# A change to a kernel

A Trainium2 kernel in raw Bass. Each change is traced through the code before it is run; then its result is given, and at the end why.

## The inputs

From the reference program:

~~~python
kernel_name = 'mk_cond_seq_d2_seqx_r8_58cd03'
~~~

The reference program's inputs, by name, type and shape:

~~~text
x: float32 [2, 512, 128]
cond_1024: float32 [2, 128]
L0_cond_ln1_g: float32 [128]
L0_cond_ln1_b: float32 [128]
L0_cond_ln2_g: float32 [128]
L0_cond_ln2_b: float32 [128]
L0_cond_ada_w: float32 [128, 768]
L0_cond_ada_b: float32 [768]
L0_cond_grid_wq: float32 [128, 128]
L0_cond_grid_wk: float32 [128, 128]
L0_cond_grid_wv: float32 [128, 128]
L0_cond_grid_wo: float32 [128, 128]
L0_cond_reg_wq: float32 [128, 128]
L0_cond_reg_wk: float32 [128, 128]
L0_cond_reg_wv: float32 [128, 128]
L0_cond_reg_wo: float32 [128, 128]
L0_cond_ent_wq: float32 [128, 128]
L0_cond_ent_wk: float32 [128, 128]
L0_cond_ent_wv: float32 [128, 128]
L0_cond_ent_wo: float32 [128, 128]
L0_cond_sem_wq: float32 [128, 128]
L0_cond_sem_wk: float32 [128, 128]
L0_cond_sem_wv: float32 [128, 128]
L0_cond_sem_wo: float32 [128, 128]
L0_cond_fus_wg: float32 [512, 4]
L0_cond_fus_bg: float32 [4]
L0_cond_fus_wo: float32 [128, 128]
L0_cond_ffn_w1: float32 [128, 512]
L0_cond_ffn_w2: float32 [512, 128]
L0_cond_ffn_w3: float32 [128, 512]
L1_cond_norm_g: float32 [128]
L1_cond_norm_b: float32 [128]
L1_cond_Wq: float32 [128, 128]
L1_cond_bq: float32 [128]
L1_cond_Wk: float32 [128, 128]
L1_cond_bk: float32 [128]
L1_cond_Wv: float32 [128, 128]
L1_cond_bv: float32 [128]
L1_cond_emb_W: float32 [128, 256]
L1_cond_emb_b: float32 [256]
L1_cond_sn_g: float32 [128]
L1_cond_sn_b: float32 [128]
L1_cond_out_W: float32 [128, 128]
L1_cond_out_b: float32 [128]
~~~

## The kernel

This version passes the check below. Parts that the changes do not touch are left out, as marked.

~~~python
from contextlib import ExitStack
import concourse.bass as bass
from concourse import mybir
F32 = mybir.dt.float32
BF16 = mybir.dt.bfloat16
ALU = mybir.AluOpType
ACT = mybir.ActivationFunctionType
AX = mybir.AxisListType
P = 128
B, S, D = 2, 512, 128
T = B * S
NT = T // P
QT = S // P
H, DH = 16, 8
G = 4
NG = H // G
F = 512
FT = F // P
SCALE = 1.0 / DH ** 0.5
TERMS = 6
DATA = TERMS * DH
MROW = 64
OUTS = 16 * 2 * 3
LOADS = 16 * (2 + 1)
ROWS = MROW + 3 * G
STEPS = 2 * B * NG
VW = 32
WARM = 20
LOOPED = STEPS // 4 - 1
C_GAIN, C_BIAS, C_NG, C_NB, C_BK, C_COND, C_ADA, C_END = 0, 3, 6, 7, 8, 9, 11, 17
A_W, A_GW, A_ID, A_HM, A_LM, A_END = 17, 17 + 768, 17 + 1024, 17 + 1152, 17 + 1280, 17 + 1304
R_G, R_BQ, R_BV, R_OB, R_COND, R_FB, R_END = 0, 256, 384, 512, 640, 896, 900
W_WO, W_FWO, W_FWG, W_W1, W_W3, W_W2, W_QV, W_K, W_OUT, W_END = (
    0, 512, 640, 656, 1168, 1680, 2192, 2448, 2576, 2704)
T_AT = (8, 11, 18, 22)
def program(nc, x, pk_a, pk_b, pk_c, rows, cst_bf, stk_c, stk_o, out):
    ctx = ExitStack()
    with ctx:
        def sb(name, shape, dt=F32):
            return ctx.enter_context(nc.sbuf_tensor(name, shape, dt))
        def sem(name):
            return ctx.enter_context(nc.semaphore(name))
        qk_dram = [[nc.dram_tensor(f"qk_{t}{s}", [B * NG, G, DH, TERMS, S], BF16).ap() for s in "kq"] for t in "gs"]
        x_sb = sb("x_sb", [P, NT, D])
        pa = sb("pa", [P, A_END])
        wb = sb("wb", [P, 1536])
        wc = sb("wc", [P, W_END])
        rw = sb("rw", [P, R_END])
        cb = sb("cb", [P, 2 * P], BF16)
# ... lines 50 to 98 left out
        kx = kvf[:, 8448:9472].rearrange("p (b s) -> p b s", b=B)
        u_sb = a_buf.rearrange("p n g s -> p (n g s)").rearrange("p (f b s) -> p f b s", f=FT, b=B)
        kt_sb = prod[:, 0:1024].rearrange("p (t d) -> p t d", t=NT)
        qT_sb = prod[:, 1024:2048].rearrange("p (b s) -> p b s", b=B)
# ... lines 103 to 114 left out
        OUT_BANKS = ((0, 1, 4), (2, 3, 6), (0, 1, 4), (0, 1, 7))
        OW = D + 4
        LAST = ((0, 1, 7), (2, 3, 4))
        ps = ctx.enter_context(nc.psum_tensor("ps", [P, 8, 512], F32))
        def bank(i):
            return ps[:, i, :]
        names = """warm_in warmed x0_in x1_in pa_in wqk_in wb_in wo_in wc_in rw_in cst_in grid0_out sem0_out grid1_out sem1_out kv_moved out_done
# ... lines 122 to 125 left out
          woT woT_sb fold_mm fold_sb oT oT_sb p_mm logits gate_exp x1_step
          var2 rstd2 xh2_ready xT2 nx2 h_mm h_tanh h_v u_ready y_mm x2_done
          var3 rstd3 xh3_ready xT3 nx3 qv_mm k_mm q_max qv_ready q_exp k_max k_exp kt_mm kt_sb ctx_mm ctx_sb qT qT_sb
          yl_mm var4 rstd4 xh4_ready xT4 h4 h4_tanh u4 z_mm o_ready gb_ready""".split()
        sm = {n: sem(n) for n in names}
# ... lines 131 to 133 left out
        def chainer(eng, s):
            count = [0]
            def link(ins):
                count[0] += 1
                ins.then_inc(s, 1)
                eng.wait_ge(s, count[0])
            return link
# ... lines 141 to 143 left out
        def _(sp):
# ... lines 145 to 154 left out
            sp.dma_start(cb[:, :], cst_bf).then_inc(sm["cst_in"], 16)
            sp.dma_start(wc[:, 0:W_W1], pk_c[:, 0:W_W1]).then_inc(sm["wo_in"], 16)
            sp.dma_start(wc[:, W_W1:W_END], pk_c[:, W_W1:W_END]).then_inc(sm["wc_in"], 16)
            def parts_out(i):
                b, n = i // 4, i % 4
                ty, side = n // 2, n % 2
                dst = qk_dram[ty][side].rearrange("(b g) h d j q -> b (g h d) j q", b=B)[b]
                runs = ((5, 1, 0), (3, 2, 0), (0, 3, 0)) if side else ((0, 3, 0), (3, 2, 1), (5, 1, 2))
                for k, (j0, c, first) in enumerate(runs):
                    sp.wait_ge(sm[f"part{k + 1}"], i + 1)
                    src = parts_mem[:, n, first:first + (c if side else 1), b, :]
                    sp.dma_start(dst[:, j0:j0 + c, :], src if side else src.broadcast_to([P, c, S])) \
                        .then_inc(qk_out[ty][b], 16)
            def load(u, bg):
                for side in range(2):
                    src = qk_dram[u % 2][side].rearrange("n h d j q -> n (d j) h q")
                    sp.dma_start(stk[0:DATA, u, side, :, :], src[bass.ds(bg, 1)].rearrange("o r h q -> (o r) h q")) \
                        .then_inc(load_done[u], 16)
                sp.dma_start(stk[MROW:ROWS, u, 1, :, :].rearrange("r h q -> r (h q)"), stk_o[:, G * S:2 * G * S]) \
                    .then_inc(load_done[u], 16)
            def max_rows(step, u):
                sp.wait_ge(sm["mt_evac"], step + 1)
                sp.dma_start(stk[MROW:ROWS, u, 1, :, :],
                             mrow[:, u % 2, :].unsqueeze(1).broadcast_to([3 * G, G, S])).then_inc(m_done[u], 16)
            def neighbours():
                sp.wait_ge(sm["tok_act"], 3 * NT)
                for slot, to, at, edge, tile_to, tile_at in ((0, 1, 0, 0, 1, 0), (2, 0, 1, P - 1, 0, 1)):
                    far = P - 1 - edge
                    end = (NT - 1) * (edge > 0)
                    for dst, src in ((kv[to:to + P - 1, slot], kv[at:at + P - 1, 1]),
                                     (kv[edge:edge + 1, slot, :, tile_to:tile_to + NT - 1],
                                      kv[far:far + 1, 1, :, tile_at:tile_at + NT - 1]),
                                     (kv[edge:edge + 1, slot, :, end], kv[edge:edge + 1, 1, :, end])):
                        sp.dma_start(dst, src).then_inc(sm["kv_moved"], 16)
# ... lines 189 to 204 left out
            def steps(it, last):
                for u in range(4):
                    n = 4 * it + u
                    if not (last and u == 3):
                        max_rows(n + 1, (u + 1) % 4)
                    if not last:
                        sp.wait_ge(sm["a_free"], 2 + 4 * (n + 1))
                        load(u, 2 * (it + 1) + u // 2)
# ... lines 213 to 221 left out
        def _(gp):
            link = chainer(gp, sm["gp_chain"])
            link(gp.memset(mhalf[:, :], -0.5))
            def inv_std(k, eps, t0, t1, var, ready):
                gp.wait_ge(*var)
                link(gp.tensor_scalar(rstd[:, k, t0:t1], mv[:, k, t0:t1, 1], eps, None, ALU.add))
                gp.tensor_tensor(rstd[:, k, t0:t1], rstd[:, k, t0:t1], mhalf[:, t0:t1], ALU.pow).then_inc(ready, 1)
# ... lines 229 to 235 left out
            def spread_v(u, bg):
                gp.tensor_copy(vb[:, u, :, :, 0:DH].rearrange("p k h (o c) -> p o k h c", o=1),
                               vc[:, u % 2, bass.ds(bg, 1)].rearrange("p o k (h c) -> p o k h c", h=G)).then_inc(v_done[u], 1)
# ... lines 239 to 283 left out
            for b in range(B):
                inv_std(2, 1e-5, QT * b, QT * (b + 1), (sm["var3"], b + 1), sm["rstd3"])
                t = slice(QT * b, QT * (b + 1))
                gp.wait_ge(sm["x2_done"], b + 1)
                gp.tensor_tensor(xgb[:, t, :], x_sb[:, t, :], cgb[:, b:b + 1, :].broadcast_to([P, QT, D]), ALU.add) \
                    .then_inc(sm["gb_ready"], 1)
            for b in range(B):
                inv_std(3, 1e-5, QT * b, QT * (b + 1), (sm["var4"], b + 1), sm["rstd4"])
        def max_evac(act, step, par):
            act.wait_ge(sm["mt_ready"], step + 1)
            act.activation(mrow[:, par, :], bank(7)[0:3 * G, 0:S // 2].bitcast(BF16), ACT.Copy).then_inc(sm["mt_evac"], 1)
        @block.scalar
        def _(act):
# ... lines 297 to 339 left out
            def o_evac(n):
                act.wait_ge(sm["a_free"], 4 * n + 2)
                act.wait_ge(sm["ot_ready"], n + 1)
                act.activation(oev[:, :], bank(6), ACT.Copy).then_inc(sm["o_evac"], 1)
            def steps(it, last):
                for u in range(4):
                    n = 4 * it + u
                    for kt in range(QT):
                        act.wait_ge(sm["a_free"], 4 * n + kt + 1)
                        for p in range(2):
                            act.wait_ge(sm["st_ready"], 8 * n + 2 * kt + p + 1)
                            act.activation(a_buf[:, kt % 2, 2 * p:2 * p + 2, :], ps[:, 2 + 2 * p:4 + 2 * p, :], ACT.Exp) \
                                .then_inc(sm["st_free"], 1)
                            if kt == 0 and p == 1:
                                o_evac(n)
                            if kt == 2 and p == 0 and not (last and u == 3):
                                max_evac(act, n + 1, (u + 1) % 2)
                        if last and u == 0 and kt == 1:
                            act.wait_ge(sm["loc_soft"], 1)
                            act.activation(ls[:, :], ls[:, :], ACT.Exp).then_inc(sm["loc_exp"], 1)
            def gate_exp(k):
                act.wait_ge(sm["logits"], k + 1)
                act.activation(gate[:, k], gate[:, k], ACT.Exp).then_inc(sm["gate_exp"], 1)
# ... lines 363 to 369 left out
            def nx2(b):
                act.wait_ge(sm["xT2"], b + 1)
                act.activation(nT[:, b, :], bank((5, 0)[b]), ACT.Identity, scale=ga[:, 1, b:b + 1],
                               bias=ba[:, 1, b:b + 1]).then_inc(sm["nx2"], 1)
            def h_tanh(b, f):
                n = FT * b + f
                act.wait_ge(sm["h_mm"], n + 1)
                if n >= 2:
                    act.wait_ge(sm["h_v"], n - 1)
                act.activation(th[:, n % 2], bank(2 + 2 * (n % 2)), ACT.Tanh, scale=0.5).then_inc(sm["h_tanh"], 1)
            def nx3(b):
                act.wait_ge(sm["xT3"], b + 1)
                act.activation(nT[:, b, :], bank(LAST[b][0]), ACT.Identity, scale=pa[:, C_NG:C_NG + 1],
                               bias=pa[:, C_NB:C_NB + 1]).then_inc(sm["nx3"], 1)
            def k_exp(b):
                act.wait_ge(sm["k_max"], b + 1)
                act.activation(kx[:, b, :], bank(LAST[b][2]), ACT.Exp, bias=ksm[:, b, 2:3],
                               accum_out=ksm[:, b, 3:4]).then_inc(sm["k_exp"], 1)
            def q_exp(b):
                act.wait_ge(sm["q_max"], b + 1)
                qb = q_sb[:, QT * b:QT * (b + 1), :]
                act.activation(qb, qb, ACT.Exp).then_inc(sm["q_exp"], 1)
            def k_copy(b):
                act.wait_ge(sm["kt_mm"], b + 1)
                act.activation(kt_sb[:, QT * b:QT * (b + 1), :], bank(LAST[b][2]).rearrange("p (t d) -> p t d", t=QT),
                               ACT.Copy).then_inc(sm["kt_sb"], 1)
            def q_copy(b):
                act.wait_ge(sm["qT"], b + 1)
                act.activation(qT_sb[:, b, :], bank(LAST[b][0]), ACT.Copy).then_inc(sm["qT_sb"], 1)
            def h4(b):
                act.wait_ge(sm["xT4"], b + 1)
                act.activation(hT[:, b, :], bank(LAST[b][0]), ACT.Identity, scale=ga[:, 2, b:b + 1],
                               bias=ba[:, 2, b:b + 1]).then_inc(sm["h4"], 1)
                act.wait_ge(sm["h4"], b + 1)
                act.activation(t4[:, b, :], hT[:, b, :], ACT.Tanh, scale=0.5).then_inc(sm["h4_tanh"], 1)
            def o_copy(t):
                act.wait_ge(sm["oT"], t + 1)
                act.activation(oT_sb[:, t % QT], bank(5 + t % 2 * 2).rearrange("p (i c) -> p i c", i=4), ACT.Copy) \
                    .then_inc(sm["oT_sb"], 1)
# ... lines 409 to 439 left out
        def _(dve):
            link = chainer(dve, sm["dve_chain"])
            def stats(k, t, src):
                link(dve.bn_stats(bst[:, t, :], src))
                return dve.bn_aggr(mv[:, k, t, :], bst[:, t, :])
            def normalise(k, t, dst, src):
                return dve.tensor_scalar(dst, src, mv[:, k, t, 0:1], rstd[:, k, t:t + 1], ALU.subtract, ALU.mult)
# ... lines 447 to 493 left out
            def row_max(step, r, par):
                dve.wait_ge(sm["s_ready"], 16 * step + r + 1)
                dve.tensor_reduce(mneg[:, par, r:r + 1], bank(r % 2), AX.X, ALU.max, negate=True) \
                    .then_inc(sm["s_max"], 1)
# ... lines 498 to 514 left out
            def o_inv(n):
                t7 = bank(7).rearrange("p (n c) -> p n c", c=VW)
                dve.wait_ge(sm["ot_ready"], n + 2)
                dve.reciprocal(orec[:, :].unsqueeze(2), t7[:, :, DH:DH + 1]).then_inc(sm["o_rec"], 1)
            def o_norm(n, ty, slot):
                t4d = bank(7).rearrange("p (q h c) -> p q h c", q=QT, c=VW)
                dve.wait_ge(sm["o_rec"], n + 1)
                dst = o_sb[:, ty, :, bass.ds(slot, 1), :].rearrange("p q o (h d) -> p q (o h) d", d=DH)
                inv = orec[:, :].rearrange("p (q h) -> p q h", q=QT).unsqueeze(3).broadcast_to([P, QT, G, DH])
                dve.tensor_tensor(dst, t4d[:, :, :, 0:DH], inv, ALU.mult).then_inc(sm["o_norm"], 1)
            def fold():
                dve.wait_ge(sm["fold_mm"], 1)
                for i, n, bk in ((0, 3, 6), (3, 1, 7)):
                    src = bank(bk)[:, 0:n * (D + 4)].rearrange("p (i c) -> p i c", i=n)
                    for b in range(B):
                        dve.tensor_tensor(wop[:, b, i:i + n, 0:D], src[:, :, 0:D],
                                          gr[:, b:b + 1, 0:D].broadcast_to([P, n, D]), ALU.mult)
                    ins = dve.tensor_copy(wop[:, :, i:i + n, D:D + 4],
                                          src[:, :, D:D + 4].unsqueeze(1).broadcast_to([P, B, n, 4]))
                ins.then_inc(sm["fold_sb"], 1)
                dve.wait_ge(sm["fold_sb"], 1)
                dve.memset(bank(6), 1.0).then_inc(sm["primed"], 1)
            for step in range(2):
                for r in range(4 * G):
                    row_max(step, r, step)
                    if step == 1 and r < 5:
                        split(0, 0, r)
                    if step == 0 and r == 8:
                        fold()
            def steps(it, last):
                for u in range(4):
                    n = 4 * it + u
                    ahead = not (last and u >= 2)
                    for kt in range(QT):
                        for r in range(4 * kt, 4 * kt + 4):
                            if ahead:
                                row_max(n + 2, r, u % 2)
                            if r < 5 and not (last and u == 3):
                                split(n + 1, (u + 1) % 2, r)
                            if r == 4:
                                o_inv(n)
                            if r == 5:
                                o_norm(n, (u + 1) % 2, 2 * it + (u + 1) // 2)
                            if last and 16 * (u - 2) + r in T_AT:
                                t = T_AT.index(16 * (u - 2) + r)
                                dve.wait_ge(sm["oT"], t + 1)
                                dve.tensor_copy(oT_sb[:, t], bank(t % 2).rearrange("p (i c) -> p i c", i=4)) \
                                    .then_inc(sm["oT_sb"], 1)
                            if last and (u, r) in ((0, 11), (0, 15), (1, 3), (1, 7)):
                                c = NT * H // 4 * (2 * u + (r % 8 == 7 or r == 15))
                                dve.wait_ge(sm["loc_sum"], 1)
                                dve.reciprocal(lsm[:, :, c:c + NT * H // 4], lsm[:, :, c:c + NT * H // 4]) \
                                    .then_inc(sm["loc_inv"], 1)
            def gate_logits(k):
                g, g3 = gate[:, k], gate_3[:, k]
                b0, _, b3 = OUT_BANKS[k]
                dve.wait_ge(sm["p_mm"], 2 * (k + 1))
                first3 = ps[:, b0:b0 + 2, 0:3 * OW].rearrange("p j (i c) -> p j c i", i=3)
                fourth = bank(b3)[:, 0:2 * OW].rearrange("p (j c) -> p j c", j=2)
                dve.tensor_reduce(g, first3[:, :, D:OW, :], AX.X, ALU.add)
                link(dve.tensor_tensor(g3, fourth[:, :, D:OW], rw[:, R_FB:R_FB + 4].unsqueeze(1).broadcast_to([P, 2, 4]),
                                       ALU.add))
                link(dve.tensor_tensor(g, g, g3, ALU.add))
                link(dve.tensor_reduce(gate_r[:, k, 0], g, AX.X, ALU.max))
                dve.tensor_tensor(g, g, gate_r[:, k, 0].unsqueeze(2).broadcast_to([P, 2, 4]), ALU.subtract) \
                    .then_inc(sm["logits"], 1)
            def x1_pair(k):
                g = gate[:, k]
                dve.wait_ge(sm["gate_exp"], k + 1)
                link(dve.tensor_reduce(gate_r[:, k, 1], g, AX.X, ALU.add))
                link(dve.reciprocal(gate_r[:, k, 1], gate_r[:, k, 1]))
                link(dve.tensor_tensor(g, g, gate_r[:, k, 1].unsqueeze(2).broadcast_to([P, 2, 4]), ALU.mult))
                for m in range(8):
                    j, i = m % 2, m // 2
                    t = 2 * k + j
                    if m >= 2:
                        dve.wait_ge(sm["x1_step"], 8 * k + m - 1)
                    src = bank(OUT_BANKS[k][j])[:, OW * i:OW * i + D] if i < 3 else \
                        bank(OUT_BANKS[k][2])[:, OW * j:OW * j + D]
                    dve.scalar_tensor_tensor(x_sb[:, t, :], src, g[:, j, i:i + 1], x_sb[:, t, :], ALU.mult, ALU.add) \
                        .then_inc(sm["x1_step"], 1)
            def norm_stats(k, b, src, ready, done=0):
                for t in range(done, QT):
                    ins = dve.bn_stats(bst[:, QT * b + t, :], src[:, t, :])
                link(ins)
                for t in range(QT):
                    ins = dve.bn_aggr(mv[:, k, QT * b + t, :], bst[:, QT * b + t, :])
                ins.then_inc(ready, 1)
            def xhat(k, b, src, var, inv, ready):
                dve.wait_ge(inv, b + 1)
                dve.wait_ge(var, b + 1)
                for t in range(QT):
                    normalise(k, QT * b + t, xh[:, QT * b + t, :], src[:, t, :]).then_inc(ready, 1)
            def tiles(b):
                return x_sb[:, QT * b:QT * (b + 1), :]
            def early_stats2(b):
                dve.wait_ge(sm["x1_step"], 16 * b + 8)
                for t in range(2):
                    dve.bn_stats(bst[:, QT * b + t, :], tiles(b)[:, t, :])
            def stats2(b):
                dve.wait_ge(sm["x1_step"], 16 * (b + 1))
                norm_stats(1, b, tiles(b), sm["var2"], done=2)
            def xh2(b):
                xhat(1, b, tiles(b), sm["var2"], sm["rstd2"], sm["xh2_ready"])
            with dve.Fori(0, LOOPED) as it:
                steps(it, False)
            l5 = ls[:, :].rearrange("p (n c) -> p n c", n=5)
            dve.wait_ge(sm["loc_scores"], 1)
            link(dve.tensor_tensor(lsm[:, :, :], l5[:, 0:4:3, :], l5[:, 1:5:3, :], ALU.max))
            dve.tensor_tensor(lsm[:, 0, :], lsm[:, 0, :], l5[:, 2, :], ALU.max).then_inc(sm["loc_max"], 1)
            steps(LOOPED, True)
            def ffn(b, f):
                n = FT * b + f
                dve.wait_ge(sm["h_tanh"], n + 1)
                dve.scalar_tensor_tensor(hv[:, n % 2], th[:, n % 2], 1.0, bank(2 + 2 * (n % 2)), ALU.add, ALU.mult) \
                    .then_inc(sm["h_v"], 1)
                dve.wait_ge(sm["h_v"], n + 1)
                dve.tensor_tensor(u_sb[:, f, b, :], hv[:, n % 2], bank(3 + 2 * (n % 2)), ALU.mult).then_inc(sm["u_ready"], 1)
            def x2(b):
                dve.wait_ge(sm["y_mm"], b + 1)
                hb = xh[:, QT * b:QT * (b + 1), :]
                link(dve.tensor_tensor(hb, bank(6).rearrange("p (t d) -> p t d", t=QT),
                                       gr[:, b:b + 1, D:2 * D].broadcast_to([P, QT, D]), ALU.mult))
                dve.tensor_tensor(tiles(b), tiles(b), hb, ALU.add).then_inc(sm["x2_done"], 1)
                dve.wait_ge(sm["x2_done"], b + 1)
                norm_stats(2, b, tiles(b), sm["var3"])
            def xh3(b):
                xhat(2, b, tiles(b), sm["var3"], sm["rstd3"], sm["xh3_ready"])
            def k_max(b):
                k = ksm[:, b, :]
                dve.wait_ge(sm["k_mm"], b + 1)
                link(dve.tensor_reduce(k[:, 0:1], bank(LAST[b][2]), AX.X, ALU.max))
                link(dve.tensor_tensor(k[:, 1:2], k[:, 0:1], pa[:, C_BK:C_BK + 1], ALU.add))
                dve.tensor_tensor(k[:, 2:3], pa[:, C_BK:C_BK + 1], k[:, 1:2], ALU.subtract).then_inc(sm["k_max"], 1)
            def heads(b):
                return q_sb[:, QT * b:QT * (b + 1), :].rearrange("p t (h d) -> p (t h) d", d=DH)
            def q_max(b):
                dve.wait_ge(sm["qv_mm"], b + 1)
                x0 = LAST[b][0]
                qv = ps[:, x0:x0 + 2, :].rearrange("p n (t c) -> p (n t) c", t=2)
                link(dve.tensor_tensor(q_sb[:, QT * b:QT * (b + 1), :], qv[:, :, 0:D],
                                       rw[:, R_BQ:R_BQ + P].unsqueeze(1).broadcast_to([P, QT, D]), ALU.add))
                link(dve.tensor_reduce(qmx[:, b, :], heads(b), AX.X, ALU.max))
                dve.tensor_tensor(heads(b), heads(b), qmx[:, b, :].unsqueeze(2).broadcast_to([P, QT * H, DH]), ALU.subtract) \
                    .then_inc(sm["q_max"], 1)
                dve.tensor_tensor(v_sb[:, QT * b:QT * (b + 1), :], qv[:, :, D:2 * D],
                                  rw[:, R_BV:R_BV + P].unsqueeze(1).broadcast_to([P, QT, D]), ALU.add) \
                    .then_inc(sm["qv_ready"], 1)
            def q_sums(b):
                dve.wait_ge(sm["q_exp"], b + 1)
                link(dve.tensor_reduce(qsm[:, b, :], heads(b), AX.X, ALU.add))
                link(dve.reciprocal(qsm[:, b, :], qsm[:, b, :]))
            def context(b):
                dve.wait_ge(sm["k_exp"], b + 1)
                link(dve.reciprocal(ksm[:, b, 4:5], ksm[:, b, 3:4]))
                dve.wait_ge(sm["ctx_mm"], b + 1)
                dve.scalar_tensor_tensor(ctx_sb[:, b, :], bank(LAST[b][1])[:, 0:D], ksm[:, b, 4:5], hmask, ALU.mult, ALU.mult) \
                    .then_inc(sm["ctx_sb"], 1)
            def stats4(b):
                dve.wait_ge(sm["yl_mm"], b + 1)
                yb = xh[:, QT * b:QT * (b + 1), :]
                link(dve.tensor_tensor(yb.rearrange("p t (h d) -> p (t h) d", d=DH),
                                       bank(LAST[b][2]).rearrange("p (g d) -> p g d", d=DH),
                                       qsm[:, b, :].unsqueeze(2).broadcast_to([P, QT * H, DH]), ALU.mult))
                norm_stats(3, b, yb, sm["var4"])
            def xh4(b):
                xhat(3, b, xh[:, QT * b:QT * (b + 1), :], sm["var4"], sm["rstd4"], sm["xh4_ready"])
            def silu4(b):
                dve.wait_ge(sm["h4_tanh"], b + 1)
                dve.scalar_tensor_tensor(t4[:, b, :], t4[:, b, :], 1.0, hT[:, b, :], ALU.add, ALU.mult) \
                    .then_inc(sm["u4"], 1)
            def result(b):
                dve.wait_ge(sm["z_mm"], b + 1)
                dve.wait_ge(sm["gb_ready"], b + 1)
                hb = xh[:, QT * b:QT * (b + 1), :]
                link(dve.tensor_tensor(hb, bank(LAST[b][1]).rearrange("p (t d) -> p t d", t=QT),
                                       cgh[:, b:b + 1, :].broadcast_to([P, QT, D]), ALU.mult))
                dve.tensor_tensor(tiles(b), hb, xgb[:, QT * b:QT * (b + 1), :], ALU.add).then_inc(sm["o_ready"], 1)
            gate_logits(0)
            o_inv(STEPS)
            o_norm(STEPS, 1, B * NG)
            x1_pair(0)
            gate_logits(1)
            early_stats2(0)
            x1_pair(1)
            stats2(0)
            gate_logits(2)
            xh2(0)
            x1_pair(2)
            early_stats2(1)
            ffn(0, 0)
            gate_logits(3)
            x1_pair(3)
            ffn(0, 1)
            ffn(0, 2)
            stats2(1)
            ffn(0, 3)
            xh2(1)
            x2(0)
            ffn(1, 0)
            ffn(1, 1)
            xh3(0)
            ffn(1, 2)
            k_max(0)
            q_max(0)
            ffn(1, 3)
            q_sums(0)
            x2(1)
            context(0)
            xh3(1)
            stats4(0)
            k_max(1)
            xh4(0)
            q_max(1)
            silu4(0)
            q_sums(1)
            result(0)
            context(1)
            stats4(1)
            xh4(1)
            silu4(1)
            result(1)
        def ffn_out(pe, b, at):
            pe.wait_ge(sm["u_ready"], FT * (b + 1))
            if b > 0:
                pe.wait_ge(sm["x2_done"], b)
            for t in at:
                for f in range(FT):
                    ins = pe.matmul(bank(6)[:, P * t:P * (t + 1)], u_sb[:, f, b, P * t:P * (t + 1)],
                                    wc[:, W_W2 + P * f:W_W2 + P * (f + 1)], start=f == 0, stop=f == FT - 1)
            if at[-1] == QT - 1:
                ins.then_inc(sm["y_mm"], 1)
        @block.tensor
        def _(pe):
            pe.sem_inc(sm["ot_ready"], 1)
            pe.sem_inc(sm["a_free"], 2)
            pe.wait_ge(sm["warm_in"], 1)
            for _ in range(WARM):
                ins = pe.matmul(bank(0), parts_mem[:, 0, 0, 0, 0:P], parts_mem[:, 0, 0, 0, :], start=True, stop=True)
            ins.then_inc(sm["warmed"], 1)
            pe.wait_ge(sm["pa_in"], 16)
            pe.wait_ge(sm["silb_ready"], 1)
            for j in range(6):
                ins = pe.matmul(bank(2)[:, 2 * j:2 * j + 2], pa[:, A_W + P * j:A_W + P * (j + 1)], sil[:, 2, :],
                                start=True, stop=True)
            ins.then_inc(sm["ada_mm"], 1)
            def transposes(bk, src, dst, ready, base):
                for t in range(QT):
                    pe.wait_ge(ready, base + t + 1)
                    ins = pe.transpose(bank(bk)[:, P * t:P * (t + 1)], src[:, base + t, :], ident)
                ins.then_inc(dst, 1)
            for b in range(B):
                transposes(b, xh1, sm["xT1"], sm["xh1_ready"], QT * b)
            for b in range(B):
                ins = pe.matmul(bank(3)[:, 256 * b:256 * (b + 1)], silb[:, b, :], pa[:, A_GW:A_GW + 256],
                                start=True, stop=True)
            ins.then_inc(sm["gr_mm"], 1)
            def qk_product(i):
                b, n = i // 4, i % 4
                pe.wait_ge(sm["nx_ready"], b + 1)
                if i >= 4:
                    pe.wait_ge(sm["resid1"], i - 3)
                pe.matmul(bank(4 + n), wb[:, P * n:P * (n + 1)], nxb[:, b, :], start=True, stop=True).then_inc(sm["qk_mm"], 1)
            def token_product(j, halves=(0, 1)):
                dst = bank(2 + j % 4)
                if halves[0] == 0:
                    if j == 0:
                        pe.wait_ge(sm["ga_ready"], 1)
                    elif j == 1:
                        pe.wait_ge(sm["gr_ready"], 1)
                    elif j < 4:
                        pe.wait_ge(sm["resid1"], 3 + j)
                    else:
                        done = j - 3
                        pe.wait_ge(sm["tok_act"], 2 * min(done, NT) + max(done - NT, 0))
                b, q = j % NT // QT, j % QT
                side, c = (nxb, 512 * (1 + j // NT)) if j < 2 * NT else (nxs, 1280)
                for half in halves:
                    ins = pe.matmul(dst[:, 256 * half:256 * (half + 1)], side[:, b, P * q:P * (q + 1)],
                                    wb[:, c + 256 * half:c + 256 * (half + 1)], start=True, stop=True)
                if halves[-1] == 1 or j >= 2 * NT:
                    ins.then_inc(sm["tok_mm"], 1)
            def token_unit(k):
                if k < 24:
                    token_product(4 + k // 2, (k % 2,))
                else:
                    token_product(k - 8, (0,))
            pe.wait_ge(sm["wqk_in"], 16)
            for i in range(6):
                qk_product(i)
            pe.wait_ge(sm["wb_in"], 16)
            for j in range(2):
                token_product(j)
                qk_product(6 + j)
            for j in range(2, 4):
                token_product(j)
            def wo_transposes():
                pe.wait_ge(sm["wo_in"], 16)
                for i in range(4):
                    ins = pe.transpose(bank(7)[:, P * i:P * (i + 1)], wc[:, W_WO + P * i:W_WO + P * (i + 1)], ident)
                ins.then_inc(sm["woT"], 1)
            def fold():
                pe.wait_ge(sm["woT_sb"], 1)
                for i in range(4):
                    dst = bank(6 + i // 3)[:, (D + 4) * (i % 3):(D + 4) * (i % 3 + 1)]
                    pe.matmul(dst[:, 0:D], woT_sb[:, i, :], wc[:, W_FWO:W_FWO + D], start=True, stop=True)
                    ins = pe.matmul(dst[:, D:D + 4], woT_sb[:, i, :], wc[:, W_FWG + 4 * i:W_FWG + 4 * (i + 1)],
                                    start=True, stop=True)
                ins.then_inc(sm["fold_mm"], 1)
            def score(u, r, step):
                h, q = r // QT, r % QT
                dst = bank(r % 2)
                if step is not None:
                    pe.wait_ge(sm["s_max"], 16 * step + r - 1)
                ins = pe.matmul(dst, stk[:, u, 1, h, P * q:P * (q + 1)], stk[:, u, 0, h, :], start=True, stop=u % 2 == 1)
                if u % 2 == 0:
                    ins = pe.matmul(dst[:, P * q:P * (q + 1)], ident_b, diag_b, start=False, stop=True)
                ins.then_inc(sm["s_ready"], 1)
            def score_t(u, kt, h, step):
                if h % 2 == 0:
                    pe.wait_ge(sm["st_free"], 8 * step + 2 * kt + h // 2 + 1)
                dst = bank(2 + h)
                ins = pe.matmul(dst, stk[:, u, 0, h, P * kt:P * (kt + 1)], stk[:, u, 1, h, :], start=True, stop=u % 2 == 1)
                if u % 2 == 0:
                    ins = pe.matmul(dst[:, P * kt:P * (kt + 1)], ident_b, diag_b, start=False, stop=True)
                if h % 2 == 1:
                    ins.then_inc(sm["st_ready"], 1)
            def weighted(u, kt, step, half):
                if half == 0:
                    pe.wait_ge(sm["st_free"], 2 + 8 * step + 2 * kt + 2)
                    if kt == 0:
                        pe.wait_ge(sm["o_evac"], step + 1)
                q = slice(S // 2 * half, S // 2 * (half + 1))
                for h in range(G):
                    ins = pe.matmul(bank(6)[VW * h:VW * (h + 1), q], vb[:, u, kt, h, :],
                                    a_buf[:, kt % 2, h, q], start=kt == 0 and half == 0, stop=kt == QT - 1 and half == 1)
                if half == 1:
                    ins.then_inc(sm["a_free"], 1)
            def o_back(n):
                pe.wait_ge(sm["mt_evac"], n + 1)
                pe.wait_ge(sm["o_evac"], n + 1)
                for q in range(QT):
                    ins = pe.transpose(bank(7)[:, P * q:P * (q + 1)], oev[:, P * q:P * (q + 1)], ident)
                ins.then_inc(sm["ot_ready"], 1)
            def max_t(step, par, normed):
                pe.wait_ge(sm["m_split"], step + 1)
                if normed is not None:
                    pe.wait_ge(sm["o_norm"], normed)
                for q in range(QT):
                    ins = pe.transpose(bank(7)[0:3 * G, P // 2 * q:P // 2 * (q + 1)].bitcast(BF16),
                                       mprt[:, par, q].rearrange("p c h -> p (c h)"), ident_b)
                ins.then_inc(sm["mt_ready"], 1)
            pe.wait_ge(sm["cst_in"], 48)
            pe.wait_ge(sm["nxs_ready"], 2)
            pe.wait_ge(sm["gr_ready"], 1)
            for step in range(2):
                pe.wait_ge(load_done[step], LOADS)
                for r in range(4 * G):
                    score(step, r, step if 16 * step + r >= 2 else None)
                    token_unit(16 * step + r)
                    if step == 0 and r == 3:
                        wo_transposes()
                    if step == 0 and r == 7:
                        fold()
                    if step == 1 and r == 8:
                        pe.wait_ge(sm["fold_sb"], 1)
                        max_t(0, 0, None)
            pe.wait_ge(m_done[0], 16)
            pe.wait_ge(sm["tok_act"], 4 * NT)
            for h in range(G):
                score_t(0, 0, h, 0)
            def out_t(t):
                b, q = t // QT, t % QT
                if t == 0:
                    pe.wait_ge(sm["loc_out"], 1)
                    pe.wait_ge(sm["s_max"], 16 * STEPS)
                elif t == QT:
                    pe.wait_ge(sm["o_norm"], STEPS + 1)
                elif t not in (1, QT + 1):
                    pe.wait_ge(sm["oT_sb"], t - 1)
                def tile(ty):
                    first = b * NG + 1
                    return o_sb[:, ty, q, first:first + NG, :].rearrange("p g c -> p (g c)")
                srcs = [tile(0), o_loc[:, 0, t, :], o_loc[:, 1, t, :], tile(1)]
                for i, src in enumerate(srcs):
                    ins = pe.transpose(bank((t % 2, 5 + t % 2 * 2)[b])[:, P * i:P * (i + 1)], src, ident)
                ins.then_inc(sm["oT"], 1)
            def steps(it, last):
                for u in range(4):
                    n = 4 * it + u
                    ahead = not (last and u >= 2)
                    w = (u + 2) % 4
                    for kt in range(QT):
                        if kt == 0 and ahead:
                            pe.wait_ge(load_done[w], LOADS * (it + 1 + (u >= 2)))
                        more = not (last and u == 3 and kt == 3)
                        if kt == 3 and more:
                            pe.wait_ge(m_done[(u + 1) % 4], 16 * (it + 1 + (u == 3)))
                        def st(h):
                            if more and kt < 3:
                                score_t(u, kt + 1, h, n)
                            elif more:
                                score_t((u + 1) % 4, 0, h, n + 1)
                        def s(i):
                            if ahead:
                                score(w, 4 * kt + i, n + 2)
                            elif 16 * (u - 2) + 4 * kt + i in T_AT:
                                out_t(T_AT.index(16 * (u - 2) + 4 * kt + i))
                        s(0)
                        st(0)
                        st(1)
                        s(1)
                        if kt == 0:
                            pe.wait_ge(v_done[u], it + 1)
                        weighted(u, kt, n, 0)
                        if kt == 1 and not (last and u == 3):
                            max_t(n + 1, (u + 1) % 2, n + 1)
                        s(2)
                        st(2)
                        st(3)
                        s(3)
                        weighted(u, kt, n, 1)
                        if kt == 0:
                            o_back(n)
            with pe.Fori(0, LOOPED) as it:
                steps(it, False)
            steps(LOOPED, True)
            def out_product(t):
                k, j = t // 2, t % 2
                pe.wait_ge(sm["oT_sb"], (QT, QT, NT, NT)[k])
                if k == 1:
                    pe.wait_ge(sm["o_evac"], STEPS + 1)
                elif k >= 2:
                    pe.wait_ge(sm["x1_step"], 8 if k == 2 else 24)
                for i in range(4):
                    bk, c = (OUT_BANKS[k][j], OW * i) if i < 3 else (OUT_BANKS[k][2], OW * j)
                    ins = pe.matmul(bank(bk)[:, c:c + OW], oT_sb[:, t % QT, i, :], wop[:, t // QT, i, :],
                                    start=True, stop=True)
                ins.then_inc(sm["p_mm"], 1)
            def h_products(b, f):
                n = FT * b + f
                pe.wait_ge(sm["nx2"], b + 1)
                if n >= 2:
                    pe.wait_ge(sm["u_ready"], n - 1)
                for k, w in enumerate((W_W1, W_W3)):
                    ins = pe.matmul(bank(2 + 2 * (n % 2) + k), wc[:, w + P * f:w + P * (f + 1)], nT[:, b, :],
                                    start=True, stop=True)
                ins.then_inc(sm["h_mm"], 1)
            def kqv(b):
                x0, x1, x2 = LAST[b]
                pe.wait_ge(sm["nx3"], b + 1)
                pe.wait_ge(sm["nx2"], B)
                pe.matmul(bank(x2), wc[:, W_K:W_K + D], nT[:, b, :], start=True, stop=True).then_inc(sm["k_mm"], 1)
                for t in range(QT):
                    ins = pe.matmul(ps[:, x0 + t // 2, 256 * (t % 2):256 * (t % 2 + 1)], nT[:, b, P * t:P * (t + 1)],
                                    wc[:, W_QV:W_QV + 256], start=True, stop=True)
                ins.then_inc(sm["qv_mm"], 1)
            def k_back(b):
                pe.wait_ge(sm["k_exp"], b + 1)
                for t in range(QT):
                    ins = pe.transpose(bank(LAST[b][2])[:, P * t:P * (t + 1)], kx[:, b, P * t:P * (t + 1)], ident)
                ins.then_inc(sm["kt_mm"], 1)
            def q_back(b):
                pe.wait_ge(sm["q_exp"], b + 1)
                pe.wait_ge(sm["qv_ready"], b + 1)
                for t in range(QT):
                    ins = pe.transpose(bank(LAST[b][0])[:, P * t:P * (t + 1)], q_sb[:, QT * b + t, :], ident)
                ins.then_inc(sm["qT"], 1)
            def context(b):
                pe.wait_ge(sm["kt_sb"], b + 1)
                pe.wait_ge(sm["qv_ready"], b + 1)
                for t in range(QT):
                    ins = pe.matmul(bank(LAST[b][1])[:, 0:D], kt_sb[:, QT * b + t, :], v_sb[:, QT * b + t, :],
                                    start=t == 0, stop=t == QT - 1)
                ins.then_inc(sm["ctx_mm"], 1)
            def linear_out(b):
                pe.wait_ge(sm["ctx_sb"], b + 1)
                pe.wait_ge(sm["qT_sb"], b + 1)
                for t in range(QT):
                    ins = pe.matmul(bank(LAST[b][2])[:, P * t:P * (t + 1)], qT_sb[:, b, P * t:P * (t + 1)], ctx_sb[:, b, :],
                                    start=True, stop=True)
                ins.then_inc(sm["yl_mm"], 1)
            def last_product(b):
                pe.wait_ge(sm["u4"], b + 1)
                for t in range(QT):
                    ins = pe.matmul(bank(LAST[b][1])[:, P * t:P * (t + 1)], t4[:, b, P * t:P * (t + 1)],
                                    wc[:, W_OUT:W_OUT + D], start=True, stop=True)
                ins.then_inc(sm["z_mm"], 1)
            def xT2(b):
                pe.wait_ge(sm["oT_sb"], NT)
                transposes((5, 0)[b], xh, sm["xT2"], sm["xh2_ready"], QT * b)
            def xT3(b):
                transposes(LAST[b][0], xh, sm["xT3"], sm["xh3_ready"], QT * b)
            def xT4(b):
                transposes(LAST[b][0], xh, sm["xT4"], sm["xh4_ready"], QT * b)
            def keep_warm(bk, n):
                for _ in range(n):
                    pe.matmul(bank(bk)[:, 0:2 * P], ident_b, cb[:, :], start=True, stop=True)
            pe.wait_ge(sm["wc_in"], 16)
            for t in range(2):
                out_product(t)
            pe.wait_ge(sm["o_norm"], STEPS)
            pe.wait_ge(sm["o_evac"], STEPS + 1)
            for q in range(QT):
                ins = pe.transpose(bank(7)[:, P * q:P * (q + 1)], oev[:, P * q:P * (q + 1)], ident)
            ins.then_inc(sm["ot_ready"], 1)
            for t in range(2, QT):
                out_product(t)
            for t in range(QT, NT):
                out_t(t)
            pe.wait_ge(sm["oT_sb"], NT)
            keep_warm(5, 8)
            out_product(4)
            out_product(5)
            keep_warm(5, 30)
            xT2(0)
            keep_warm(7, 10)
            h_products(0, 0)
            out_product(6)
            out_product(7)
            h_products(0, 1)
            h_products(0, 2)
            h_products(0, 3)
            keep_warm(6, 12)
            ffn_out(pe, 0, (0, 1))
            xT2(1)
            ffn_out(pe, 0, (2, 3))
            h_products(1, 0)
            h_products(1, 1)
            keep_warm(7, 18)
            xT3(0)
            h_products(1, 2)
            kqv(0)
            h_products(1, 3)
            k_back(0)
            pe.wait_ge(sm["x2_done"], 1)
            keep_warm(6, 24)
            ffn_out(pe, 1, range(QT))
            q_back(0)
            keep_warm(5, 16)
            context(0)
            linear_out(0)
            keep_warm(5, 8)
            xT3(1)
            keep_warm(5, 8)
            kqv(1)
            xT4(0)
            keep_warm(5, 16)
            k_back(1)
            q_back(1)
            keep_warm(5, 8)
            last_product(0)
            context(1)
            keep_warm(5, 8)
            linear_out(1)
            keep_warm(5, 32)
            xT4(1)
            keep_warm(5, 18)
            last_product(1)
def _constants():
    import numpy as np
    bf = mybir.dt.np(BF16)
    tok = np.arange(S)
    tile, at = tok // P, tok % P
    kside = np.zeros((MROW - DATA, S), np.float32)
    qside = np.zeros((MROW - DATA, S), np.float32)
    for t in range(QT):
        s = np.sign(tile - t).astype(np.float32)
        kside[3 * t] = -s * P * (tile - t)
        kside[3 * t + 1] = -s * at
        kside[3 * t + 2] = s
        qside[3 * t] = tile == t
        qside[3 * t + 1] = tile == t
        qside[3 * t + 2] = (tile == t) * at
    stk_c = np.zeros((MROW - DATA, 4, 2, G, S), np.float32)
    for u in (0, 2):
        stk_c[:, u, 0] = kside[:, None, :]
        stk_c[:, u, 1] = qside[:, None, :]
    stk_o = np.zeros((3, G, 4, 2, G, S), np.float32)
    for h in range(G):
        stk_o[:, h, :, 0, h] = 1.0
    i = np.arange(P)
    diag = -np.abs(i[:, None] - i[None, :]).astype(np.float32)
    cst_bf = np.concatenate([np.eye(P, dtype=np.float32), diag], 1)
    hmask = (i[:, None] // DH == i[None, :] // DH).astype(np.float32)
    lmask = np.zeros((P, 3, NT), np.float32)
    for t in range(NT):
        if t % QT == 0:
            lmask[0, 0, t] = -1e9
        if t % QT == QT - 1:
            lmask[P - 1, 2, t] = -1e9
    return (np.eye(P, dtype=np.float32), hmask, lmask.reshape(P, 3 * NT), cst_bf.astype(bf),
            stk_c.reshape(MROW - DATA, -1).astype(bf), stk_o.reshape(3 * G, -1).astype(bf))
def kernel(**inputs):
    import numpy as np
    import concourse.bacc as bacc
    from concourse.bass_utils import run_bass_kernel_spmd as run
    a = {k: np.asarray(v) for k, v in inputs.items()}
    l0 = {k[8:]: v for k, v in a.items() if k.startswith("L0_cond_")}
    l1 = {k[8:]: v for k, v in a.items() if k.startswith("L1_cond_")}
    eye, hmask, lmask, cst_bf, stk_c, stk_o = _constants()
    def block(w, j):
        return w[..., P * j:P * (j + 1)]
    aw, ab, ew, eb = l0["ada_w"], l0["ada_b"], l1["emb_W"], l1["emb_b"]
    cond = a["cond_1024"]
    cols = np.stack([l0["ln1_g"], l0["ln2_g"], l1["sn_g"], l0["ln1_b"], l0["ln2_b"], l1["sn_b"], l1["norm_g"], l1["norm_b"],
                     l1["bk"], cond[0], cond[1], block(ab, 1), block(ab, 4), block(eb, 0), block(ab, 0), block(ab, 3),
                     block(eb, 1)], 1)
    pk_a = np.concatenate([cols, block(aw, 1), block(aw, 4), block(ew, 0), block(aw, 0), block(aw, 3), block(ew, 1),
                           block(aw, 2), block(aw, 5), eye, hmask, lmask], 1)
    pk_b = np.concatenate([l0["grid_wk"], l0["grid_wq"], l0["sem_wk"], l0["sem_wq"],
                           l0["reg_wq"], l0["ent_wq"], l0["grid_wv"], l0["sem_wv"],
                           l0["reg_wk"], l0["reg_wv"], l0["ent_wk"], l0["ent_wv"]], 1)
    fwg = l0["fus_wg"].reshape(4, P, 4).transpose(1, 0, 2).reshape(P, 16)
    w2 = l0["ffn_w2"].reshape(FT, P, D).transpose(1, 0, 2).reshape(P, FT * D)
    pk_c = np.concatenate([l0["grid_wo"], l0["reg_wo"], l0["ent_wo"], l0["sem_wo"], l0["fus_wo"], fwg,
                           l0["ffn_w1"], l0["ffn_w3"], w2, l1["Wq"], l1["Wv"], l1["Wk"], l1["out_W"]], 1)
    row = np.concatenate([block(ab, 2), block(ab, 5), l1["bq"], l1["bv"], l1["out_b"], cond[0], cond[1], l0["fus_bg"]])
    arrays = {"x": a["x"], "pk_a": pk_a, "pk_b": pk_b, "pk_c": pk_c, "rows": np.broadcast_to(row, (P, R_END)),
              "cst_bf": cst_bf, "stk_c": stk_c, "stk_o": stk_o}
    arrays = {k: np.ascontiguousarray(v) for k, v in arrays.items()}
    nc = bacc.Bacc("TRN2", target_bir_lowering=False, num_devices=1)
    args = [nc.dram_tensor(k, v.shape, mybir.dt.from_np(v.dtype), kind="ExternalInput").ap() for k, v in arrays.items()]
    args.append(nc.dram_tensor("out", (B, S, D), F32, kind="ExternalOutput").ap())
    program(nc, *args)
    r = run(nc, [arrays], core_ids=[0])
    return r.results[0]["out"]
~~~

## The check

Each version is built for the chip and then run in the instruction-level simulator with its race detector on. The run must end, and the outputs must be finite and agree with the reference within bounds. A version can fail by a data race, a semaphore race, a deadlock, NaN or inf, wrong values, a read of memory that it has not written, or a refusal by the build. The simulator fills memory that was never written with NaN and refuses most reads of bytes that still belong to an earlier tile.

## Change 1, to the kernel above

~~~diff
--- before.py
+++ after.py
@@ -734,16 +734,6 @@
             xh4(1)
             silu4(1)
             result(1)
-        def ffn_out(pe, b, at):
-            pe.wait_ge(sm["u_ready"], FT * (b + 1))
-            if b > 0:
-                pe.wait_ge(sm["x2_done"], b)
-            for t in at:
-                for f in range(FT):
-                    ins = pe.matmul(bank(6)[:, P * t:P * (t + 1)], u_sb[:, f, b, P * t:P * (t + 1)],
-                                    wc[:, W_W2 + P * f:W_W2 + P * (f + 1)], start=f == 0, stop=f == FT - 1)
-            if at[-1] == QT - 1:
-                ins.then_inc(sm["y_mm"], 1)
         @block.tensor
         def _(pe):
             pe.sem_inc(sm["ot_ready"], 1)
@@ -960,6 +950,16 @@
                     ins = pe.matmul(bank(2 + 2 * (n % 2) + k), wc[:, w + P * f:w + P * (f + 1)], nT[:, b, :],
                                     start=True, stop=True)
                 ins.then_inc(sm["h_mm"], 1)
+            def ffn_out(b, f):
+                pe.wait_ge(sm["u_ready"], FT * b + f + 1)
+                if b > 0 and f == 0:
+                    pe.wait_ge(sm["x2_done"], b)
+                for t in range(QT):
+                    ins = pe.matmul(bank(6)[:, P * t:P * (t + 1)], u_sb[:, f, b, P * t:P * (t + 1)],
+                                    wc[:, W_W2 + P * f:W_W2 + P * (f + 1)], start=f == 0 and t == 0,
+                                    stop=f == FT - 1 and t == QT - 1)
+                if f == FT - 1:
+                    ins.then_inc(sm["y_mm"], 1)
             def kqv(b):
                 x0, x1, x2 = LAST[b]
                 pe.wait_ge(sm["nx3"], b + 1)
@@ -1034,22 +1034,27 @@
             out_product(7)
             h_products(0, 1)
             h_products(0, 2)
+            ffn_out(0, 0)
             h_products(0, 3)
-            keep_warm(6, 12)
-            ffn_out(pe, 0, (0, 1))
+            ffn_out(0, 1)
+            ffn_out(0, 2)
+            keep_warm(7, 8)
+            ffn_out(0, 3)
             xT2(1)
-            ffn_out(pe, 0, (2, 3))
+            keep_warm(7, 8)
             h_products(1, 0)
             h_products(1, 1)
-            keep_warm(7, 18)
+            keep_warm(7, 4)
+            ffn_out(1, 0)
             xT3(0)
             h_products(1, 2)
+            ffn_out(1, 1)
             kqv(0)
             h_products(1, 3)
+            ffn_out(1, 2)
             k_back(0)
-            pe.wait_ge(sm["x2_done"], 1)
-            keep_warm(6, 24)
-            ffn_out(pe, 1, range(QT))
+            keep_warm(5, 8)
+            ffn_out(1, 3)
             q_back(0)
             keep_warm(5, 16)
             context(0)
~~~

### Trace

1. The diff, in order.
 - The module-level `ffn_out(pe, b, at)` is removed. It waited for all four `u_ready` of a batch and wrote bank 6 column block by column block.
 - A new `ffn_out(b, f)` stands inside the tensor block. It waits `u_ready >= FT*b+f+1`, and at f == 0 of b = 1 also `x2_done >= 1`. It writes four 128-column blocks of bank 6, with `start` only at f = 0, t = 0 and `stop` only at the end, and gives `y_mm` at f = 3.
 - Batch 0 schedule: the `ffn_out(0, f)` calls are interleaved with `h_products`. `keep_warm(6, 12)` goes, and `keep_warm(7, 8)` comes before `ffn_out(0, 3)` and again after `xT2(1)`.
 - Batch 1 schedule: `keep_warm(7, 18)` becomes `keep_warm(7, 4)`, and `ffn_out(1, 0..2)` are spread over the sequence. `wait_ge(x2_done, 1)` and `keep_warm(6, 24)` go. `keep_warm(5, 8)` comes after `k_back(0)`, then `ffn_out(1, 3)`.

2. Does the single `start` accumulate correctly? At f = 0, t = 0 the matmul writes 128 partitions of bank 6 in columns 0:128. By the Trainium skill's page on PSUM, the first matmul of a group clears the bits of the whole 2 KiB bank over the quadrants written, here all four. The blocks t = 1, 2, 3 of f = 0 then find clear bits and overwrite. For f = 1..3 the bits are set and every block adds. No other matmul may write bank 6 between f = 0 and f = 3. In between stand `h_products` (banks 2 to 5), `keep_warm(7, ...)`, `xT3(0)` (bank 0), `kqv(0)` (banks 0, 1, 7), `k_back(0)` (bank 7) and `keep_warm(5, 8)`. None names bank 6, so the sum is right.

3. Is bank 6 free at `ffn_out(0, 0)`? Its last user is OUT_BANKS[1] = (2, 3, 6), read by `x1_pair(1)`, which brings `x1_step` to 16. `out_product(6)` precedes on the same queue and waits `x1_step >= 24`. Closed.
 For `ffn_out(1, 0)` the reader is `x2(0)`. Its bank 6 product is linked before `x2_done` rises, and `if b > 0 and f == 0: pe.wait_ge(sm["x2_done"], b)` covers it. The removed bare wait on `x2_done` guarded only the removed `keep_warm(6, 24)` and the old batch 1 call.

4. The new `u_ready` waits, by number. `ffn_out(0, 0)` needs 1, `ffn_out(0, 1)` 2, `ffn_out(0, 2)` 3, `ffn_out(0, 3)` 4, and then 5, 6, 7, 8 for batch 1. Each count comes from VectorE's `ffn(b, f)` in the same order, and the increment sits on the instruction that writes `u_sb[:, f, b, :]`. The bytes read are therefore written.

5. Can these waits close a cycle?
 - u_ready 3 needs `ffn(0, 2)`, behind `x1_pair(3)`. That needs `out_product(7)` and `h_products(0, 2)`, both issued earlier.
 - u_ready 4 needs `stats2(1)` (x1_step 32) and `h_products(0, 3)`, issued.
 - u_ready 5 needs `h_products(1, 0)`, issued; `x2(0)` before it needs `y_mm` 1, given by `ffn_out(0, 3)`.
 - u_ready 6 comes from `ffn(1, 1)`, ahead of `xh3(0)` on VectorE. u_ready 7 comes from `ffn(1, 2)`, ahead of `k_max(0)`, and its product was issued before.
 - u_ready 8 comes from `ffn(1, 3)`, behind `q_max(0)`, which needs `qv_mm` from `kqv(0)`, issued.
 ScalarE's call order is left out. Since VectorE puts `ffn(1, 1)` before `xh3(0)` and `ffn(1, 2)` before `k_max(0)`, any order in which the earlier version ended has those tanhs before `nx3(0)` and `k_exp(0)`. No cycle is found.

6. Does the first `keep_warm(7, 8)` hit bank 7 while `x1_pair(3)` reads it? OUT_BANKS[3] puts the fourth products in bank 7, read at m = 6 and 7. The queue has just passed `ffn_out(0, 2)`, so u_ready is at least 3. That increment belongs to `ffn(0, 2)`, which follows `x1_pair(3)` on VectorE. The Trainium skill's page on PSUM states that VectorE's queue is strict FIFO, so the bank 7 reads are over when that later instruction completes. Before the change, `stats2(1)` with `x1_step >= 32` stood in this chain; now it rests on VectorE order, as `fold_sb` does for its earlier bank 6 reads. Probably sound, though with less margin.

7. The second `keep_warm(7, 8)` and `keep_warm(7, 4)`: `xT2(1)` waits on `xh2(1)`, behind `stats2(1)`, so bank 7's readers have ended. `kqv(0)` puts K into bank 7 only later, on the same queue. Closed.

8. `keep_warm(5, 8)` after `k_back(0)`: who still needs bank 5? `h_products(1, 3)` has n = 7, so it writes `bank(2 + 2 * (n % 2) + k)`, that is banks 4 and 5. Bank 5 holds the W3 product, 512 columns. Its reader is `ffn(1, 3)`: `dve.tensor_tensor(u_sb[:, f, b, :], hv[:, n % 2], bank(3 + 2 * (n % 2)), ALU.mult)`, bank 5, giving u_ready = 8.
 `keep_warm` writes `bank(5)[:, 0:256]` with `start=True`. The queue before it has passed u_ready >= 7 in `ffn_out(1, 2)` and k_exp >= 1 in `k_back(0)`. The wait for 8 comes only in `ffn_out(1, 3)`, after the writes.

9. Does `k_exp` order it indirectly? `k_exp(0)` waits `k_max` 1. VectorE's order is `ffn(1, 2)`, `k_max(0)`, `q_max(0)`, `ffn(1, 3)`, so k_max 1 is given before `ffn(1, 3)` is reached. On ScalarE, a call ahead of `k_exp(0)` could be `h_tanh(1, 3)`, waiting h_v >= 6, or `q_exp(0)`, waiting q_max 1; both counts precede `ffn(1, 3)`. ScalarE waits on VectorE results from after it, such as those behind `xT3(1)`, need TensorE work issued later. Nothing orders the read before the overwrite.
 In time the order is bad as well: after `k_max(0)` VectorE has several `q_max(0)` instructions to run, while TensorE has four transposes and then the filler. Columns 0:256 would likely be replaced by identity-times-constant values before the read. In the earlier version this place wrote bank 6, and bank 5 was first written after u_ready 8.

10. The remaining bank 5 fillers, from `keep_warm(5, 16)` on, come after `ffn_out(1, 3)` and its wait for 8. Operands are bfloat16 identity and constants as before, and no buffer grows.

11. Weighing: accumulation, waits and bank 6 reuse hold. The bank 7 filler rests on VectorE order. The bank 5 filler is an unordered TensorE write against a VectorE read on every schedule, with wrong values as a later consequence. The forecast is a data race on PSUM bank 5 between `keep_warm(5, 8)` and `ffn(1, 3)`.

Verdict before the run: it fails with a data race (chance of passing: 3 in 100).

### Result

The version failed with a data race.

~~~text
PsumBankConflict: PSUM bank conflict (core 0): DVE READ(ps) and the earlier PE WRITE(ps) both use PSUM bank 5, partitions 0-31, and nothing orders them: the earlier instruction is PE instruction #1713 and engine DVE is only synchronized with PE instructions through #1697.
Prior Instruction I-3599 :  PE Matmult out=[dt.float32@ps_set+2560:[[4096, 128], [1, 256]]] in=[dt.bfloat16@cb_set:[[256, 128], [1, 256]], dt.bfloat16@cb_set:[[256, 128], [1, 128]]] start_tensor_calc=True stop_tensor_calc=True tile_size=(128, 128) tile_position=(0, 0) 
Current Instruction I-1837 : DVE TensorTensor wait:S[h_v]>=8 out=[dt.float32@parts_set+3584:[[6144, 128], [1, 512]]] in=[dt.float32@kv_set+5632:[[10240, 128], [1, 512]], dt.float32@ps_set+2560:[[4096, 128], [1, 512]]] op=AluOpType.mult  update:S[u_ready]++1
~~~

## Trying a fix

Steps 8 and 9 found this fault. PE #1713, a 256-column `Matmult` at `ps_set+2560`, comes from `keep_warm(5, 8)` after `k_back(0)`; the DVE `TensorTensor` waiting `h_v` >= 8 is the second operation of `ffn(1, 3)`, reading bank 5. DVE is ordered only through PE #1697.

~~~diff
--- before.py
+++ after.py
@@ -1054,5 +1054,5 @@
             ffn_out(1, 2)
             k_back(0)
-            keep_warm(5, 8)
+            keep_warm(3, 8)
             ffn_out(1, 3)
             q_back(0)
~~~

Bank 3 was last filled by `h_products(1, 2)` and last read by `ffn(1, 2)`, whose `u_ready` 7 is awaited in `ffn_out(1, 2)`, before the filler. The next writer is `kqv(1)`, later on the same queue, and its first matmul there has `start=True`. No wait or count changes. The remaining risk is a second fault in the later tail; the bank 7 fillers stand earlier and were not reported. Chance of passing: 92 in 100.

The patched version passed the check.

The patched version passed in the simulator and was not run on a chip. The pass confirms that the bank 5 conflict was the only one the check met here. The patch cures the fault: the filler now writes a bank whose last reader gave the awaited `u_ready` 7. It adds no wait and gives up no part of the change. Placing the old filler behind `ffn_out(1, 3)` and its wait for 8 would also mend it.

## Why change 1 failed

The deciding rule is that two engines must not use one PSUM bank and quadrant without an order between them; it is in the message and in the Trainium skill's page on PSUM. Before the change the filler here named bank 6, and bank 5 was first written again behind the wait for all of batch 1's `u_ready`. A chip would be exposed too: the filler can overwrite columns 0:256 before they are read, or collide with the read. Not run.

The trace in hindsight. Steps 8 and 9 decided it, and the message names the pair that they named. One detail is false: step 1 calls the removed `ffn_out` module-level, but it stood inside `program`, beside the tensor block. Nothing rests on that. Step 5 rested partly on ScalarE's left-out call order. The patched version keeps the spread `ffn_out` calls, the single `start` of step 2 and the bank 7 fillers of steps 6 and 7, so in the simulator the doubts about a deadlock, about the accumulation and about bank 7 are settled. The overwritten values in step 9 were not shown by a run. The trace named no second fault, and none appeared.

To carry over. When a filler matmul is moved or its bank changed, find the last product in that bank and its reader on the other engine, and check that a wait ahead of the filler reaches the count that very reader gives, or a count given only after that reader is done, as for the bank 7 fillers here; a count given before the reader does not order it.
